# A change to a kernel

A Trainium2 kernel in Tile for eight cores. Each change is traced through the code before it is run; then its result is given, and at the end why.

## The inputs

From the reference program:

~~~python
kernel_name = 'mk_xattn_ffn_d1_seqx_r8_f5a9f1'
~~~

The reference program's inputs, by name, type and shape, before any split over the cores:

~~~text
x: bfloat16 [16, 256, 128]
ctx_1024: bfloat16 [16, 64, 128]
L0_xattn_Wk: bfloat16 [128, 128]
L0_xattn_Wv: bfloat16 [128, 128]
L0_xattn_bv: bfloat16 [128]
L0_xattn_Wq: bfloat16 [128, 128]
L0_xattn_bq: bfloat16 [128]
L0_xattn_Wo: bfloat16 [128, 128]
L0_xattn_bo: bfloat16 [128]
L0_ffn_Wr: bfloat16 [128, 8]
L0_ffn_br: bfloat16 [8]
L0_ffn_W1: bfloat16 [8, 128, 512]
L0_ffn_b1: bfloat16 [8, 512]
L0_ffn_g1: bfloat16 [8, 512]
L0_ffn_be1: bfloat16 [8, 512]
L0_ffn_W2: bfloat16 [8, 512, 128]
L0_ffn_b2: bfloat16 [8, 128]
L0_ffn_g2: bfloat16 [8, 128]
L0_ffn_be2: bfloat16 [8, 128]
~~~

## The kernel

This version passes the check below.

~~~python
import ml_dtypes
import numpy as np
from concourse import mybir
from concourse.libnrt import (
    PhysicalAddress,
    get_dma_mask_from_physical,
    logical_to_physical_core_id,
)
BF = mybir.dt.bfloat16
F16 = mybir.dt.float16
F32 = mybir.dt.float32
U32 = mybir.dt.uint32
AF = mybir.ActivationFunctionType
ALU = mybir.AluOpType
AX = mybir.AxisListType
ET = mybir.EngineType
EPS = 1e-5
CHIP = ("core_a", "core_b", "hbm")
def input_shard_spec():
    return {"x": (CHIP, None, None), "ctx_1024": (CHIP, None, None)}
def _route(arm, src_rank, dst_rank):
    base = arm.logical - arm.logical % 8
    s = logical_to_physical_core_id(base + src_rank, arm.node_id_4, trn_type="TRN2")
    d = logical_to_physical_core_id(base + dst_rank, arm.node_id_4, trn_type="TRN2")
    return PhysicalAddress.from_phys(d, node_id=arm.node_id_4), get_dma_mask_from_physical(s, d)
def kernel(tc, ins, outs):
    nc = tc.nc
    pe, act, dve, pool, sp = nc.tensor, nc.scalar, nc.vector, nc.gpsimd, nc.sync
    W = {k: ins["L0_ffn_" + k] for k in ("Wr", "br", "W1", "b1", "g1", "be1", "W2", "b2", "g2", "be2")}
    A = {k: ins["L0_xattn_" + k] for k in ("Wk", "Wv", "bv", "Wq", "bq", "Wo", "bo")}
    blob = np.zeros((128, 128 * 3 + 12), np.float32)
    eye = np.eye(128, dtype=np.float32)
    blob[:, 0:128] = eye
    blob[:, 128:256] = eye
    blob[127, 128:256] = -1.0
    blob[:, 255] = 0.0
    blob[0, 256 + 127] = 1.0
    for j in range(4):
        blob[j, 384 + j] = 1.0
        blob[j, 388 + j] = -1.0
        blob[4 + j, 388 + j] = 1.0
    cdram = nc.inline_tensor(blob.astype(ml_dtypes.bfloat16), name="consts_bf")
    sb_cm = tc.sbuf_pool(name="sb", bufs=1)
    wk_cm = tc.sbuf_pool(name="wk", bufs=2)
    ps_cm = tc.psum_pool(name="ps", bufs=1)
    with sb_cm as sb, wk_cm as wk, ps_cm as ps:
        def T(shape, dt, name):
            return sb.tile(shape, dt, name=name)
        def PS(tag, shape, dt, name):
            return ps.tile(shape, dt, name=name, tag=tag, bufs={"z": 3, "h": 2, "a": 1, "s": 1, "m": 1}[tag])
        C = T([128, 396], BF, "C")
        X = T([128, 2, 2, 128], BF, "X")
        CTX = T([128, 128], BF, "CTX")
        WK, WQ, WV, WO = (T([128, 128], BF, n) for n in ("WK", "WQ", "WV", "WO"))
        W1 = T([128, 8, 512], BF, "W1")
        W2 = T([128, 8, 4, 128], BF, "W2")
        W1p = T([128, 8, 512], BF, "W1p")
        W2p = T([128, 8, 4, 128], BF, "W2p")
        GBR = T([16, 512], BF, "GBR")
        BQ = T([128, 2], BF, "BQ")
        BO = T([1, 128], BF, "BO")
        BR = T([1, 8], BF, "BR")
        WR = T([128, 8], BF, "WR")
        G2R = T([12, 2, 128], BF, "G2R")
        FR = T([12, 2, 128], BF, "FR")
        B2R = T([8, 2, 128], BF, "B2R")
        ones = T([128, 128], BF, "ones")
        dve.memset(ones[:], 1.0)
        junk = T([128, 512], BF, "junk")
        dve.memset(junk[:], 0.0)
        IH = T([128, 128], F16, "IH")
        IB = T([128, 128], BF, "IB")
        sp.dma_start(out=X[:], in_=ins["x"][:, :, :].rearrange("b (p a) d -> p b a d", a=2))
        act.dma_start(out=WQ[:], in_=A["Wq"][:, :])
        sp.dma_start(out=WK[:], in_=A["Wk"][:, :])
        act.dma_start(out=BQ[:, 0:1], in_=A["bq"][:].rearrange("(p o) -> p o", o=1))
        act.dma_start(out=WO[:], in_=A["Wo"][:, :])
        act.preload_act_table_set("natural_log_exp_and_others")
        sp.dma_start(out=CTX[:], in_=ins["ctx_1024"][:, :, :].rearrange("b c d -> (b c) d"))
        sp.dma_start(out=WV[:], in_=A["Wv"][:, :])
        sp.dma_start(out=C[:], in_=cdram[:, :])
        pool.affine_select(out=IB[:], in_=ones[:], pattern=[[-1, 128]], compare_op=ALU.is_equal, fill=0.0, base=0, channel_multiplier=1)
        pool.affine_select(out=IH[:], in_=ones[:], pattern=[[-1, 128]], compare_op=ALU.is_equal, fill=0.0, base=0, channel_multiplier=1)
        pool.dma_start(out=BO[:], in_=A["bo"][:].rearrange("(o p) -> o p", o=1))
        pool.dma_start(out=BQ[:, 1:2], in_=A["bv"][:].rearrange("(p o) -> p o", o=1))
        pool.dma_start(out=GBR[0:8, :], in_=W["g1"][:, :])
        pool.dma_start(out=GBR[8:16, :], in_=W["be1"][:, :])
        pool.dma_start(out=W1p[127:128, :, :], in_=W["b1"][:, :].rearrange("(o e) f -> o e f", o=1))
        for e in range(0, 8, 2):
            sp.dma_start(out=W1[:, e:e + 2, :], in_=W["W1"][e:e + 2, :, :].rearrange("e d f -> d e f"))
            if e == 2:
                sp.dma_start(out=W2[:, 0:2], in_=W["W2"][0:2, :, :].rearrange("e (f c) d -> f e c d", c=4))
        for e in range(2, 8, 2):
            sp.dma_start(out=W2[:, e:e + 2], in_=W["W2"][e:e + 2, :, :].rearrange("e (f c) d -> f e c d", c=4))
        pool.dma_start(out=WR[:], in_=W["Wr"][:, :])
        pool.dma_start(out=BR[:], in_=W["br"][:].rearrange("(o p) -> o p", o=1))
        pool.memset(B2R[:], 0.0)
        pool.memset(G2R[:], 0.0)
        pool.memset(FR[:], 0.0)
        pool.dma_start(out=B2R[4:8], in_=W["b2"][:, :].rearrange("(g j) d -> j g d", g=2))
        pool.dma_start(out=G2R[0:4], in_=W["g2"][:, :].rearrange("(g j) d -> j g d", g=2))
        pool.dma_start(out=FR[4:8], in_=W["g2"][:, :].rearrange("(g j) d -> j g d", g=2))
        pool.dma_start(out=FR[8:12], in_=W["be2"][:, :].rearrange("(g j) d -> j g d", g=2))
        iota = T([128, 8], F32, "iota")
        pool.iota(iota[:], pattern=[[1, 8]], base=0, channel_multiplier=0, allow_small_or_imprecise_dtypes=True)
        eps1 = T([128, 1], F32, "eps1")
        dve.memset(eps1[:], EPS)
        xaT = T([128, 2, 256], F16, "xaT")
        dve.memset(xaT[:], 1.0)
        xnT = T([128, 4, 128], F16, "xnT")
        dve.memset(xnT[:], 1.0)
        VO = T([128, 2, 2, 128], F16, "VO")
        dve.memset(VO[:], 0.0)
        O512 = T([128, 1], BF, "O512")
        dve.memset(O512[:], 1.0 / 512)
        O128 = T([128, 1], BF, "O128")
        dve.memset(O128[:], 1.0 / 128)
        ONEH = T([1, 128], F16, "ONEH")
        dve.memset(ONEH[:], 1.0)
        jp = PS("z", [128, 512], F32, "jp")
        def warm(n, w=512):
            for _ in range(n):
                pe.matmul(jp[:, 0:w], lhsT=junk[:, 0:128], rhs=junk[:, 0:w], start=True, stop=True)
        XA = T([128, 4, 128], F16, "XA")
        XN = T([128, 4, 128], F16, "XN")
        st1 = T([128, 4, 6], F32, "st1")
        mv1 = T([128, 4, 2], F32, "mv1")
        lv1 = T([128, 4], F32, "lv1")
        rs1 = T([128, 4], F32, "rs1")
        P = T([128, 2, 2, 64], F16, "P")
        psm = T([128, 4], F32, "psm")
        nmx = T([128, 4], F32, "nmx")
        rinv = T([128, 4], F32, "rinv")
        PT = T([128, 2, 128], F16, "PT")
        X2 = T([128, 4, 128], F32, "X2")
        st2 = T([128, 4, 6], F32, "st2")
        mv2 = T([128, 4, 2], F32, "mv2")
        lv2s = T([128, 4], F32, "lv2s")
        rs2 = T([128, 4], F32, "rs2")
        def bn(b, src, st):
            for a in range(2):
                dve.bn_stats(st[:, 2 * b + a, :], src(2 * b + a))
        def ag(b, st, mv):
            for i in (2 * b, 2 * b + 1):
                dve.bn_aggr(mv[:, i, :], st[:, i, :])
        def rstd(b, mv, lv, rs):
            r = slice(2 * b, 2 * b + 2)
            act.activation(lv[:, r], mv[:, r, 1], AF.Ln, bias=eps1[:, 0:1])
            act.activation(rs[:, r], lv[:, r], AF.Exp, scale=-0.5)
        def norm(b, out, src, mv, rs):
            for i in (2 * b, 2 * b + 1):
                dve.tensor_scalar(out[:, i, :], src(i), mv[:, i, 0:1], rs[:, i:i + 1], op0=ALU.subtract, op1=ALU.mult)
        def turn(b, src, dst):
            tp = PS("h", [128, 2, 128], F16, "tp")
            for a in range(2):
                pe.transpose(tp[:, a, :], src[:, 2 * b + a, :], IH[:])
            return lambda: act.copy(dst, tp[0:127, :, :])
        xs = lambda i: X[:, i // 2, i % 2, :]
        x2s = lambda i: X2[:, i, :]
        W1P = {}
        def prep_w1(e, tag="z"):
            w1_p = PS(tag, [128, 512], F32, "w1_p")
            pe.matmul(w1_p[:], lhsT=C[:, 128:256], rhs=W1[:, e, :], start=True, stop=True)
            return lambda: act.copy(W1p[0:127, e, :], w1_p[0:127, :])
        GB = T([128, 8, 4, 2], BF, "GB")
        def prep_gb():
            gb_p = PS("m", [128, 4, 16], BF, "gb_p")
            for c in range(4):
                pe.transpose(gb_p[:, c, :], GBR[:, c::4], IB[0:16, 0:16])
            dve.tensor_copy(GB[:].rearrange("p e c s -> p c s e"), gb_p[:].rearrange("p c (s e) -> p c s e", s=2))
        def prep_w2(e):
            pool.tensor_tensor(W2p[:, e], W2[:, e], GB[:, e, :, 0:1].broadcast_to([128, 4, 128]), op=ALU.mult)
        CDB = T([8, 2, 4, 128], BF, "CDB")
        G2B = T([12, 2, 4, 128], BF, "G2B")
        CDP, CDRP = {}, {}
        def rows_a(g):
            CDP[g] = PS("a", [128, 4, 2], F32, "cd_p")
            for j in range(4):
                for c in range(4):
                    pe.matmul(CDP[g][:, j, :], lhsT=W2[:, 4 * g + j, c, :], rhs=GB[:, 4 * g + j, c, :], start=c == 0, stop=c == 3)
        def rows_b(g):
            CDc = T([128, 2, 4], BF, f"CDc{g}")
            dve.tensor_copy(CDc[:].rearrange("p s j -> p j s"), CDP[g][:])
            CDP[g] = CDc
        def rows_c(g):
            CDRP[g] = PS("a", [8, 128], BF, "cdr_p")
            pe.transpose(CDRP[g][:], CDP[g][:].rearrange("p s j -> p (s j)"), IB[:])
        def rows_d(g):
            CDR = T([8, 1, 128], BF, f"CDR{g}")
            dve.tensor_tensor(CDR[:, 0, :], CDRP[g][:], B2R[:, g, :], op=ALU.add)
            dve.tensor_tensor(CDB[:, g], CDR[:].broadcast_to([8, 4, 128]), C[0:8, 388:392].rearrange("p (j o) -> p j o", o=1).broadcast_to([8, 4, 128]), op=ALU.mult)
        def prep_g2(g):
            pool.tensor_tensor(G2B[:, g], G2R[:, g:g + 1, :].broadcast_to([12, 4, 128]), C[0:12, 384:388].rearrange("p (j o) -> p j o", o=1).broadcast_to([12, 4, 128]), op=ALU.mult)
        WRp = T([128, 8], F16, "WRp")
        def prep_wr():
            wr_p = PS("m", [128, 8], F32, "wr_p")
            pe.matmul(wr_p[:], lhsT=C[:, 128:256], rhs=WR[:], start=True, stop=False)
            pe.matmul(wr_p[:], lhsT=C[0:1, 256:384], rhs=BR[0:1, :], start=False, stop=True)
            dve.tensor_copy(WRp[:], wr_p[:])
        LG = T([128, 4, 8], F32, "LG")
        mx8 = T([128, 4, 8], F32, "mx8")
        ix8 = T([128, 4, 8], U32, "ix8")
        ixf = T([128, 4, 2], F32, "ixf")
        dl = T([128, 4], F32, "dl")
        ex = T([128, 4], F32, "ex")
        gk = T([128, 4, 2], F32, "gk")
        exq = T([128, 4], F32, "exq")
        geq = T([128, 4, 2, 8], F32, "geq")
        gate = T([128, 4, 8], F32, "gate")
        CM = [[T([128, 2, 12], BF, f"CM{b}{g}") for g in range(2)] for b in range(2)]
        def router_a(b):
            r = slice(2 * b, 2 * b + 2)
            lg_p = PS("m", [128, 2, 8], F32, "lg_p")
            for a in range(2):
                pe.matmul(lg_p[:, a, :], lhsT=xnT[:, 2 * b + a, :], rhs=WRp[:], start=True, stop=True)
            dve.tensor_copy(LG[:, r, :], lg_p[:])
            for i in (2 * b, 2 * b + 1):
                dve.max(mx8[:, i, :], LG[:, i, :])
            for i in (2 * b, 2 * b + 1):
                dve.max_index(ix8[:, i, :], mx8[:, i, :], LG[:, i, :])
            dve.tensor_tensor(dl[:, r], mx8[:, r, 1], mx8[:, r, 0], op=ALU.subtract)
            act.activation(ex[:, r], dl[:, r], AF.Exp)
            dve.tensor_copy(ixf[:, r, :], ix8[:, r, 0:2])
        def router_b(b):
            r = slice(2 * b, 2 * b + 2)
            dve.tensor_scalar(exq[:, r], ex[:, r], 1.0, None, op0=ALU.add)
            dve.reciprocal(gk[:, r, 0], exq[:, r])
            dve.tensor_tensor(gk[:, r, 1], gk[:, r, 0], ex[:, r], op=ALU.mult)
            for a in range(2):
                i = 2 * b + a
                for k in range(2):
                    dve.tensor_scalar(geq[:, i, k, :], iota[:], ixf[:, i, k:k + 1], gk[:, i, k:k + 1], op0=ALU.is_equal, op1=ALU.mult)
            dve.tensor_tensor(gate[:, r, :], geq[:, r, 0, :], geq[:, r, 1, :], op=ALU.add)
            for g in range(2):
                dve.tensor_copy(CM[b][g][:, :, 8:12], gate[:, r, 4 * g:4 * g + 4])
        OUT = T([128, 2, 2, 128], BF, "OUT")
        RCV = T([128, 7, 2, 256], BF, "RCV")
        H, HQ, Z, ST, ACC, WW, WWQ, VEE, R1, R2, S2, MSB, PR, GC = ({} for _ in range(14))
        def mm1(i, hc):
            b, e = i // 8, i % 8
            xr = xnT[:, 2 * b:2 * b + 2, :].rearrange("p a t -> p (a t)")
            if hc == 0:
                H[i] = wk.tile([128, 4, 256], BF, name="H", bufs=4)
                HQ[i] = wk.tile([128, 4, 256], BF, name="HQ", bufs=4)
            hp = PS("h", [128, 2, 256], F32, "hp")
            for k in range(2):
                pe.matmul(hp[:, k, :], lhsT=W1p[:, e, 2 * hc + k::4], rhs=xr, start=True, stop=True)
            act.activation(H[i][:, 2 * hc:2 * hc + 2, :], hp[:], AF.Relu)
        def sq(i, hc):
            hs = slice(2 * hc, 2 * hc + 2)
            eng = pool if hc == 0 and i >= 6 and i < 15 else dve
            eng.tensor_tensor(HQ[i][:, hs, :], H[i][:, hs, :], H[i][:, hs, :], op=ALU.mult)
        def mm2(i):
            g, j, e = i // 4, i % 4, i % 8
            if j % 2 == 0:
                Z[g, j // 2] = PS("z", [128, 2, 256], F32, "zt")
            z = Z[g, j // 2]
            for c in range(4):
                pe.matmul(z[:, j % 2, :], lhsT=W2p[:, e, c, :], rhs=H[i][:, c, :], start=c == 0 and j % 2 == 0, stop=False)
        def stat(i):
            g, j = i // 4, i % 4
            if j == 0:
                ST[g] = PS("s", [128, 2, 2, 4], F32, "st")
            for s, src in ((0, H[i]), (1, HQ[i])):
                for t in range(2):
                    for c in ((0, 1, 2, 3) if s == 0 else (2, 3, 0, 1)):
                        pe.matmul(ST[g][:, t, s, j:j + 1], lhsT=src[:, c, 128 * t:128 * t + 128], rhs=O512[:, 0:1], start=c == (0, 2)[s], stop=c == (3, 1)[s])
        def s1a(g):
            st = ST[g]
            MSB[g] = wk.tile([128, 2, 8], BF, name="MSb")
            msq = wk.tile([128, 2, 4], F32, name="msq")
            ve = wk.tile([128, 2, 4], F32, name="ve")
            lv = wk.tile([128, 2, 4], F32, name="lv")
            VEE[g] = wk.tile([128, 2, 4], F32, name="vee")
            m = wk.tile([128, 2, 4], F32, name="m")
            dve.tensor_copy(m[:], st[:, :, 0, :])
            dve.tensor_tensor(msq[:], m[:], m[:], op=ALU.mult)
            dve.scalar_tensor_tensor(ve[:], st[:, :, 1, :], EPS, msq[:], op0=ALU.add, op1=ALU.subtract)
            dve.tensor_scalar(ve[:], ve[:], EPS, None, op0=ALU.max)
            act.activation(lv[:], ve[:], AF.Ln)
            act.activation(MSB[g][:, :, 4:8], lv[:], AF.Exp, scale=0.5)
            dve.tensor_copy(MSB[g][:, :, 0:4], m[:])
            dve.tensor_scalar(VEE[g][:], ve[:], EPS, None, op0=ALU.mult)
        def s1b(g):
            r1_p = PS("m", [8, 2, 128], BF, "r1_p")
            for t in range(2):
                pe.transpose(r1_p[:, t, :], MSB[g][:, t, :], IB[:])
            R1[g] = wk.tile([8, 256], BF, name="R1")
            dve.tensor_copy(R1[g][:], r1_p[:].rearrange("p t d -> p (t d)"))
        def s2a(g, k):
            if k == 0:
                WW[g] = wk.tile([128, 4, 256], BF, name="WW")
                WWQ[g] = wk.tile([128, 4, 256], BF, name="WWQ")
            for j in (2 * k, 2 * k + 1):
                pe.matmul(Z[g, k][:, j % 2, :], lhsT=CDB[:, g % 2, j, :], rhs=R1[g][:], start=False, stop=j % 2 == 1)
            ks = slice(2 * k, 2 * k + 2)
            act.activation(WW[g][:, ks, :], Z[g, k][:], AF.Relu)
            dve.tensor_tensor(WWQ[g][:, ks, :], WW[g][:, ks, :], WW[g][:, ks, :], op=ALU.mult)
        def s2b(g):
            S2[g] = PS("m", [128, 2, 2, 4], F32, "s2")
            for j in range(4):
                for s, src in ((0, WW[g]), (1, WWQ[g])):
                    for t in range(2):
                        pe.matmul(S2[g][:, t, s, j:j + 1], lhsT=src[:, j, 128 * t:128 * t + 128], rhs=O128[:, 0:1], start=True, stop=True)
        LV2, MU2 = {}, {}
        def s2c(g):
            s2 = S2[g]
            msq2 = wk.tile([128, 2, 4], F32, name="msq2")
            v2 = wk.tile([128, 2, 4], F32, name="v2")
            LV2[g] = wk.tile([128, 2, 4], F32, name="lv2")
            MU2[g] = wk.tile([128, 2, 4], F32, name="mu2")
            dve.tensor_copy(MU2[g][:], s2[:, :, 0, :])
            dve.tensor_tensor(msq2[:], MU2[g][:], MU2[g][:], op=ALU.mult)
            dve.tensor_tensor(v2[:], s2[:, :, 1, :], msq2[:], op=ALU.subtract)
            dve.scalar_tensor_tensor(v2[:], v2[:], 0.0, VEE[g][:], op0=ALU.max, op1=ALU.add)
            act.activation(LV2[g][:], v2[:], AF.Ln)
            act.activation(LV2[g][:], LV2[g][:], AF.Exp, scale=-0.5)
        def s2d(g):
            b, gg = g // 2, g % 2
            cm = CM[b][gg]
            gsl = gate[:, 2 * b:2 * b + 2, 4 * gg:4 * gg + 4]
            dve.tensor_tensor(cm[:, :, 0:4], LV2[g][:], gsl, op=ALU.mult)
            dve.scalar_tensor_tensor(cm[:, :, 4:8], cm[:, :, 0:4], -1.0, MU2[g][:], op0=ALU.mult, op1=ALU.mult)
        def s2e(g):
            r2_p = PS("m", [12, 2, 128], BF, "r2_p")
            for t in range(2):
                pe.transpose(r2_p[:, t, :], CM[g // 2][g % 2][:, t, :], IB[:])
            R2[g] = wk.tile([12, 256], BF, name="R2")
            dve.tensor_copy(R2[g][:], r2_p[:].rearrange("p t d -> p (t d)"))
        def s3a(g, k, tag="m"):
            if k == 0:
                PR[g] = wk.tile([128, 4, 256], BF, name="PR")
            gc = PS(tag, [128, 2, 256], F32, "gc")
            for kk in range(2):
                pe.matmul(gc[:, kk, :], lhsT=G2B[:, g % 2, 2 * k + kk, :], rhs=R2[g][:], start=True, stop=True)
            ks = slice(2 * k, 2 * k + 2)
            dve.tensor_tensor(PR[g][:, ks, :], gc[:], WW[g][:, ks, :], op=ALU.mult)
        def s3b(g, k):
            gg, b = g % 2, g // 2
            if k == 0:
                if gg == 0:
                    ACC[b] = PS("a", [128, 2, 128], F32, "acc")
                for t in range(2):
                    pe.matmul(ACC[b][:, t, :], lhsT=R2[g][:, 128 * t:128 * t + 128], rhs=FR[:, gg, :], start=gg == 0 and t == 0, stop=False)
            for t in range(2):
                for j in (2 * k, 2 * k + 1):
                    pe.matmul(ACC[b][:, t, :], lhsT=PR[g][:, j, 128 * t:128 * t + 128], rhs=IB[:], start=False, stop=gg == 1 and j == 3 and t == 1)
            if gg == 1 and k == 1:
                dve.tensor_tensor(OUT[:, b], ACC[b][:], X2[:, 2 * b:2 * b + 2, :], op=ALU.add)
        def nmax(b, t_p):
            dve.tensor_reduce(nmx[:, 2 * b:2 * b + 2], t_p[:], axis=AX.X, op=ALU.max, negate=True)
        def expo(b, t_p):
            for a in range(2):
                i = 2 * b + a
                act.activation(P[:, b, a, :], t_p[:, a, :], AF.Exp, bias=nmx[:, i:i + 1], accum_out=psm[:, i:i + 1])
        def scores(b, tag):
            t_p = PS(tag, [128, 2, 64], F32, "t_p")
            for a in range(2):
                pe.matmul(t_p[:, a, :], lhsT=xaT[:, b, 128 * a:128 * a + 128], rhs=MQ[:, 64 * b:64 * b + 64], start=True, stop=True)
            return t_p
        def ptrans(b):
            pt_p = PS("h", [128, 128], F16, "pt_p")
            pe.transpose(pt_p[:], P[:, b].rearrange("p a k -> p (a k)"), IH[:])
            dve.tensor_copy(PT[:, b, :], pt_p[:])
            dve.reciprocal(rinv[:, 2 * b:2 * b + 2], psm[:, 2 * b:2 * b + 2])
        def attend(b):
            o_p = PS("s", [128, 2, 128], F32, "o_p")
            pe.matmul(o_p[:], lhsT=PT[:, b, :], rhs=VO[:, b], start=True, stop=True)
            for a in range(2):
                i = 2 * b + a
                dve.scalar_tensor_tensor(X2[:, i, :], o_p[:, a, :], rinv[:, i:i + 1], X[:, b, a, :], op0=ALU.mult, op1=ALU.add)
        with tc.manual_schedule(engines={ET.PE, ET.Activation, ET.DVE, ET.Pool}):
            warm(6)
            bn(0, xs, st1)
            ag(0, st1, mv1)
            rstd(0, mv1, lv1, rs1)
            WQC = T([128, 128], F16, "WQC")
            dve.tensor_tensor(WQC[:, 0:127], WQ[:, 0:127], WQ[:, 127:128].broadcast_to([128, 127]), op=ALU.subtract)
            dve.tensor_copy(WQC[:, 127:128], BQ[:, 0:1])
            bn(1, xs, st1)
            cT_p = PS("a", [128, 128], BF, "cT_p")
            pe.transpose(cT_p[:], CTX[:], IB[:])
            gt_p = PS("m", [128, 128], F32, "gt_p")
            pe.matmul(gt_p[:], lhsT=WK[:], rhs=WQC[:], start=True, stop=True)
            wo_p = PS("s", [128, 128], BF, "wo_p")
            pe.transpose(wo_p[:], WO[:], IB[:])
            cdup = T([128, 2, 2, 64], BF, "cdup")
            dve.tensor_copy(cdup[:], cT_p[:].rearrange("p (b o k) -> p b o k", b=2, o=1).broadcast_to([128, 2, 2, 64]))
            GT = T([128, 128], F16, "GT")
            act.mul(GT[:], gt_p[:], float(1.0 / np.sqrt(128.0)))
            woT = T([128, 128], BF, "woT")
            act.copy(woT[:], wo_p[:])
            norm(0, XA, xs, mv1, rs1)
            ag(1, st1, mv1)
            rstd(1, mv1, lv1, rs1)
            m_p = PS("m", [128, 128], F32, "m_p")
            pe.matmul(m_p[:], lhsT=GT[:], rhs=cdup[:, :, 0, :], start=True, stop=True)
            MQ = T([128, 128], F16, "MQ")
            dve.tensor_copy(MQ[:], m_p[:])
            x0 = turn(0, XA, xaT[0:127, 0, :].rearrange("p (a t) -> p a t", a=2))
            x0()
            hv_p = PS("m", [128, 128], F32, "hv_p")
            pe.matmul(hv_p[:], lhsT=WV[:], rhs=woT[:], start=True, stop=True)
            HV = T([128, 128], F16, "HV")
            act.copy(HV[:], hv_p[:])
            norm(1, XA, xs, mv1, rs1)
            t0 = scores(0, "s")
            nmax(0, t0)
            vo_p = PS("a", [128, 2, 128], F32, "vo_p")
            for b in range(2):
                pe.matmul(vo_p[:, b, :], lhsT=BQ[:, 1:2].broadcast_to([128, 128]), rhs=woT[:], start=True, stop=False)
                pe.matmul(vo_p[:, b, :], lhsT=ones[0:1, :], rhs=BO[0:1, :], start=False, stop=False)
                pe.matmul(vo_p[:, b, :], lhsT=cdup[:, b].rearrange("p a k -> p (a k)"), rhs=HV[:], start=False, stop=True)
            expo(0, t0)
            for a in range(2):
                act.copy(VO[64 * a:64 * a + 64, :, a, :], vo_p[64 * a:64 * a + 64, :, :])
            x1 = turn(1, XA, xaT[0:127, 1, :].rearrange("p (a t) -> p a t", a=2))
            x1()
            w0 = prep_w1(0)
            t1 = scores(1, "m")
            nmax(1, t1)
            w0()
            expo(1, t1)
            ptrans(0)
            w1 = prep_w1(1)
            attend(0)
            w1()
            bn(0, x2s, st2)
            ptrans(1)
            ag(0, st2, mv2)
            rstd(0, mv2, lv2s, rs2)
            w2 = prep_w1(2)
            attend(1)
            w2()
            norm(0, XN, x2s, mv2, rs2)
            bn(1, x2s, st2)
            ag(1, st2, mv2)
            rstd(1, mv2, lv2s, rs2)
            w3 = prep_w1(3)
            n0 = turn(0, XN, xnT[0:127, 0:2, :])
            n0()
            w3()
            prep_gb()
            prep_w2(0)
            prep_w2(1)
            norm(1, XN, x2s, mv2, rs2)
            for i in range(16):
                q, r = i // 4, i % 4
                if q >= 1 and r == 1:
                    s1a(q - 1)
                mm1(i, 0)
                sq(i, 0)
                mm1(i, 1)
                if i == 0:
                    n1 = turn(1, XN, xnT[0:127, 2:4, :])
                    n1()
                    prep_wr()
                if i < 4:
                    prep_w1(4 + i, "a")()
                if 2 <= i < 8:
                    prep_w2(i)
                if i in (6, 7):
                    prep_g2(i - 6)
                if i in (4, 6):
                    rows_c(i // 2 - 2)
                    rows_d(i // 2 - 2)
                if i in (1, 3):
                    router_a(i // 2)
                if i in (2, 4):
                    router_b(i // 2 - 1)
                if q >= 1 and r == 2:
                    s2a(q - 1, 0)
                if q >= 1 and r == 3:
                    s2a(q - 1, 1)
                if q >= 2 and r == 0:
                    s2b(q - 2)
                    s2c(q - 2)
                if q >= 2 and r == 1:
                    s3a(q - 2, 0)
                if q >= 2 and r == 2:
                    s3b(q - 2, 1)
                sq(i, 1)
                if q >= 2 and r == 0:
                    s2d(q - 2)
                if i >= 1:
                    mm2(i - 1)
                if q >= 2 and r == 1:
                    s3b(q - 2, 0)
                    s3a(q - 2, 1)
                if i >= 1:
                    stat(i - 1)
                if i in (3, 5):
                    rows_a(i // 2 - 1)
                    rows_b(i // 2 - 1)
                if q >= 1 and r == 1:
                    s1b(q - 1)
                if q >= 2 and r == 0:
                    s2e(q - 2)
            mm2(15)
            s2b(2)
            s2c(2)
            stat(15)
            s2d(2)
            s1a(3)
            s2e(2)
            s1b(3)
            s3a(2, 0)
            s2a(3, 0)
            s3b(2, 0)
            s2a(3, 1)
            s3a(2, 1)
            s2b(3)
            s2c(3)
            s3b(2, 1)
            s2d(3)
            s2e(3)
            s3a(3, 0)
            s3a(3, 1, "h")
            s3b(3, 0)
            s3b(3, 1)
        o = outs[0][:, :, :].rearrange("(r b) (p a) d -> p r b (a d)", b=2, a=2)
        n_in = None
        with tc.collective(replica_groups=[list(range(8))], shared_outs=[RCV[:]], sems=1) as cc:
            (recv,) = cc.sems
            for arm in tc.SwitchCoreId([ET.Pool, ET.SP], n=256):
                rank = arm.logical % 8
                if rank:
                    pa, mask = _route(arm, rank, 0)
                    cc.remote_dma(RCV[:, rank - 1], OUT[:].rearrange("p b a d -> p b (a d)"), remote_sem=recv, pid=pa.pnc, routing_id=pa.rid, dma_engine_mask=mask)
                else:
                    total = sum(_route(arm, r, 0)[1].bit_count() for r in range(1, 8))
                    cc.wait_entry_barrier(synchronizes=[RCV[:]])
                    cc.wait_inc(recv, total, acquire=[RCV[:]])
                    sp.dma_start(out=o[:, 0], in_=OUT[:].rearrange("p b a d -> p b (a d)"))
                    sp.dma_start(out=o[:, 1:8], in_=RCV[:])
~~~

## The check

Each version is built for the chip and then run in the instruction-level simulator with its race detector on. The run must end, and the outputs must be finite and agree with the reference within bounds. A version can fail by a data race, a semaphore race, a deadlock, NaN or inf, wrong values, a read of memory that it has not written, or a refusal by the build. The simulator fills memory that was never written with NaN and refuses most reads of bytes that still belong to an earlier tile. Tile gives a tile its slot at its first write; tiles of one tag take their slots in the order in which the code first writes them, while other ready work may be reordered; a deadlock over slots is found when the kernel is built. The race detector takes semaphore waits and drains, with what follows from them, as order. Queue order serves between TensorE's matmuls and transposes, except in the row-tile case below; on another engine it does not order a compute instruction's write after an earlier compute instruction's read, whatever the distance. It also counts as data races, when nothing orders them, two engines on one PSUM bank and 32-partition quadrant, reads included; two matmuls from different row tiles of one tiling mode into one bank and quadrant; and two Pool instructions in which different Q7 cores both read or both write the same 16 partitions, the cores being counted from each operand's start partition. A wait on an engine's compute instruction covers its earlier compute instructions. Most reads of SBUF or PSUM bytes last written under another tensor's name are refused, padding included.

## Change 1, to the kernel above

~~~diff
--- before.py
+++ after.py
@@ -49,6 +49,7 @@
         def PS(tag, shape, dt, name):
             return ps.tile(shape, dt, name=name, tag=tag, bufs={"z": 3, "h": 2, "a": 1, "s": 1, "m": 1}[tag])
         C = T([128, 396], BF, "C")
+        IB = C[:, 0:128]
         X = T([128, 2, 2, 128], BF, "X")
         CTX = T([128, 128], BF, "CTX")
         WK, WQ, WV, WO = (T([128, 128], BF, n) for n in ("WK", "WQ", "WV", "WO"))
@@ -69,18 +70,15 @@
         junk = T([128, 512], BF, "junk")
         dve.memset(junk[:], 0.0)
         IH = T([128, 128], F16, "IH")
-        IB = T([128, 128], BF, "IB")
         sp.dma_start(out=X[:], in_=ins["x"][:, :, :].rearrange("b (p a) d -> p b a d", a=2))
         act.dma_start(out=WQ[:], in_=A["Wq"][:, :])
-        sp.dma_start(out=WK[:], in_=A["Wk"][:, :])
-        act.dma_start(out=BQ[:, 0:1], in_=A["bq"][:].rearrange("(p o) -> p o", o=1))
-        act.dma_start(out=WO[:], in_=A["Wo"][:, :])
+        sp.dma_start(out=C[:], in_=cdram[:, :])
+        act.dma_start(out=WK[:], in_=A["Wk"][:, :])
         act.preload_act_table_set("natural_log_exp_and_others")
+        sp.dma_start(out=BQ[:, 0:1], in_=A["bq"][:].rearrange("(p o) -> p o", o=1))
         sp.dma_start(out=CTX[:], in_=ins["ctx_1024"][:, :, :].rearrange("b c d -> (b c) d"))
+        sp.dma_start(out=WO[:], in_=A["Wo"][:, :])
         sp.dma_start(out=WV[:], in_=A["Wv"][:, :])
-        sp.dma_start(out=C[:], in_=cdram[:, :])
-        pool.affine_select(out=IB[:], in_=ones[:], pattern=[[-1, 128]], compare_op=ALU.is_equal, fill=0.0, base=0, channel_multiplier=1)
-        pool.affine_select(out=IH[:], in_=ones[:], pattern=[[-1, 128]], compare_op=ALU.is_equal, fill=0.0, base=0, channel_multiplier=1)
         pool.dma_start(out=BO[:], in_=A["bo"][:].rearrange("(o p) -> o p", o=1))
         pool.dma_start(out=BQ[:, 1:2], in_=A["bv"][:].rearrange("(p o) -> p o", o=1))
         pool.dma_start(out=GBR[0:8, :], in_=W["g1"][:, :])
@@ -184,11 +182,11 @@
             CDP[g] = CDc
         def rows_c(g):
             CDRP[g] = PS("a", [8, 128], BF, "cdr_p")
-            pe.transpose(CDRP[g][:], CDP[g][:].rearrange("p s j -> p (s j)"), IB[:])
+            pe.transpose(CDRP[g][:], CDP[g][:].rearrange("p s j -> p (s j)"), IB)
         def rows_d(g):
             CDR = T([8, 1, 128], BF, f"CDR{g}")
             dve.tensor_tensor(CDR[:, 0, :], CDRP[g][:], B2R[:, g, :], op=ALU.add)
-            dve.tensor_tensor(CDB[:, g], CDR[:].broadcast_to([8, 4, 128]), C[0:8, 388:392].rearrange("p (j o) -> p j o", o=1).broadcast_to([8, 4, 128]), op=ALU.mult)
+            pool.tensor_tensor(CDB[:, g], CDR[:].broadcast_to([8, 4, 128]), C[0:8, 388:392].rearrange("p (j o) -> p j o", o=1).broadcast_to([8, 4, 128]), op=ALU.mult)
         def prep_g2(g):
             pool.tensor_tensor(G2B[:, g], G2R[:, g:g + 1, :].broadcast_to([12, 4, 128]), C[0:12, 384:388].rearrange("p (j o) -> p j o", o=1).broadcast_to([12, 4, 128]), op=ALU.mult)
         WRp = T([128, 8], F16, "WRp")
@@ -207,32 +205,36 @@
         exq = T([128, 4], F32, "exq")
         geq = T([128, 4, 2, 8], F32, "geq")
         gate = T([128, 4, 8], F32, "gate")
-        CM = [[T([128, 2, 12], BF, f"CM{b}{g}") for g in range(2)] for b in range(2)]
-        def router_a(b):
-            r = slice(2 * b, 2 * b + 2)
-            lg_p = PS("m", [128, 2, 8], F32, "lg_p")
-            for a in range(2):
-                pe.matmul(lg_p[:, a, :], lhsT=xnT[:, 2 * b + a, :], rhs=WRp[:], start=True, stop=True)
-            dve.tensor_copy(LG[:, r, :], lg_p[:])
-            for i in (2 * b, 2 * b + 1):
-                dve.max(mx8[:, i, :], LG[:, i, :])
-            for i in (2 * b, 2 * b + 1):
-                dve.max_index(ix8[:, i, :], mx8[:, i, :], LG[:, i, :])
-            dve.tensor_tensor(dl[:, r], mx8[:, r, 1], mx8[:, r, 0], op=ALU.subtract)
-            act.activation(ex[:, r], dl[:, r], AF.Exp)
-            dve.tensor_copy(ixf[:, r, :], ix8[:, r, 0:2])
-        def router_b(b):
-            r = slice(2 * b, 2 * b + 2)
-            dve.tensor_scalar(exq[:, r], ex[:, r], 1.0, None, op0=ALU.add)
-            dve.reciprocal(gk[:, r, 0], exq[:, r])
-            dve.tensor_tensor(gk[:, r, 1], gk[:, r, 0], ex[:, r], op=ALU.mult)
-            for a in range(2):
-                i = 2 * b + a
-                for k in range(2):
-                    dve.tensor_scalar(geq[:, i, k, :], iota[:], ixf[:, i, k:k + 1], gk[:, i, k:k + 1], op0=ALU.is_equal, op1=ALU.mult)
-            dve.tensor_tensor(gate[:, r, :], geq[:, r, 0, :], geq[:, r, 1, :], op=ALU.add)
-            for g in range(2):
-                dve.tensor_copy(CM[b][g][:, :, 8:12], gate[:, r, 4 * g:4 * g + 4])
+        CM = T([128, 2, 2, 2, 12], BF, "CM")
+        gte = T([128, 4, 2, 8], F32, "gte")
+        def router(part):
+            if part == 0:
+                lg_p = PS("m", [128, 4, 8], F32, "lg_p")
+                for i in range(4):
+                    pe.matmul(lg_p[:, i, :], lhsT=xnT[:, i, :], rhs=WRp[:], start=True, stop=True)
+                dve.tensor_copy(LG[:], lg_p[:])
+            elif part == 1:
+                for i in range(4):
+                    dve.max(mx8[:, i, :], LG[:, i, :])
+                for i in range(4):
+                    dve.max_index(ix8[:, i, :], mx8[:, i, :], LG[:, i, :])
+                dve.tensor_tensor(dl[:], mx8[:, :, 1], mx8[:, :, 0], op=ALU.subtract)
+                dve.tensor_copy(ixf[:], ix8[:, :, 0:2])
+                act.activation(ex[:], dl[:], AF.Exp)
+            elif part == 2:
+                dve.tensor_tensor(geq[:], iota[:].rearrange("p (a k e) -> p a k e", a=1, k=1).broadcast_to([128, 4, 2, 8]), ixf[:].rearrange("p a (k e) -> p a k e", e=1).broadcast_to([128, 4, 2, 8]), op=ALU.is_equal)
+                dve.tensor_scalar(exq[:], ex[:], 1.0, None, op0=ALU.add)
+            elif part == 3:
+                dve.reciprocal(gk[:, :, 0], exq[:])
+            elif part == 4:
+                dve.tensor_tensor(gk[:, :, 1], gk[:, :, 0], ex[:], op=ALU.mult)
+            elif part == 5:
+                dve.tensor_tensor(gte[:], geq[:], gk[:].rearrange("p a (k e) -> p a k e", e=1).broadcast_to([128, 4, 2, 8]), op=ALU.mult)
+            elif part == 6:
+                dve.tensor_tensor(gate[:], gte[:, :, 0, :], gte[:, :, 1, :], op=ALU.add)
+            else:
+                for g in range(2):
+                    dve.tensor_copy(CM[:, :, g, :, 8:12], gate[:, :, 4 * g:4 * g + 4].rearrange("p (b a) e -> p b a e", b=2))
         OUT = T([128, 2, 2, 128], BF, "OUT")
         RCV = T([128, 7, 2, 256], BF, "RCV")
         H, HQ, Z, ST, ACC, WW, WWQ, VEE, R1, R2, S2, MSB, PR, GC = ({} for _ in range(14))
@@ -284,7 +286,7 @@
         def s1b(g):
             r1_p = PS("m", [8, 2, 128], BF, "r1_p")
             for t in range(2):
-                pe.transpose(r1_p[:, t, :], MSB[g][:, t, :], IB[:])
+                pe.transpose(r1_p[:, t, :], MSB[g][:, t, :], IB)
             R1[g] = wk.tile([8, 256], BF, name="R1")
             dve.tensor_copy(R1[g][:], r1_p[:].rearrange("p t d -> p (t d)"))
         def s2a(g, k):
@@ -317,14 +319,14 @@
             act.activation(LV2[g][:], LV2[g][:], AF.Exp, scale=-0.5)
         def s2d(g):
             b, gg = g // 2, g % 2
-            cm = CM[b][gg]
+            cm = CM[:, b, gg]
             gsl = gate[:, 2 * b:2 * b + 2, 4 * gg:4 * gg + 4]
             dve.tensor_tensor(cm[:, :, 0:4], LV2[g][:], gsl, op=ALU.mult)
             dve.scalar_tensor_tensor(cm[:, :, 4:8], cm[:, :, 0:4], -1.0, MU2[g][:], op0=ALU.mult, op1=ALU.mult)
         def s2e(g):
             r2_p = PS("m", [12, 2, 128], BF, "r2_p")
             for t in range(2):
-                pe.transpose(r2_p[:, t, :], CM[g // 2][g % 2][:, t, :], IB[:])
+                pe.transpose(r2_p[:, t, :], CM[:, g // 2, g % 2, t, :], IB)
             R2[g] = wk.tile([12, 256], BF, name="R2")
             dve.tensor_copy(R2[g][:], r2_p[:].rearrange("p t d -> p (t d)"))
         def s3a(g, k, tag="m"):
@@ -344,7 +346,7 @@
                     pe.matmul(ACC[b][:, t, :], lhsT=R2[g][:, 128 * t:128 * t + 128], rhs=FR[:, gg, :], start=gg == 0 and t == 0, stop=False)
             for t in range(2):
                 for j in (2 * k, 2 * k + 1):
-                    pe.matmul(ACC[b][:, t, :], lhsT=PR[g][:, j, 128 * t:128 * t + 128], rhs=IB[:], start=False, stop=gg == 1 and j == 3 and t == 1)
+                    pe.matmul(ACC[b][:, t, :], lhsT=PR[g][:, j, 128 * t:128 * t + 128], rhs=IB, start=False, stop=gg == 1 and j == 3 and t == 1)
             if gg == 1 and k == 1:
                 dve.tensor_tensor(OUT[:, b], ACC[b][:], X2[:, 2 * b:2 * b + 2, :], op=ALU.add)
         def nmax(b, t_p):
@@ -377,35 +379,36 @@
             WQC = T([128, 128], F16, "WQC")
             dve.tensor_tensor(WQC[:, 0:127], WQ[:, 0:127], WQ[:, 127:128].broadcast_to([128, 127]), op=ALU.subtract)
             dve.tensor_copy(WQC[:, 127:128], BQ[:, 0:1])
-            bn(1, xs, st1)
-            cT_p = PS("a", [128, 128], BF, "cT_p")
-            pe.transpose(cT_p[:], CTX[:], IB[:])
+            dve.tensor_copy(IH[:], IB)
+            dve.bn_stats(st1[:, 2, :], X[:, 1, 0, :])
+            norm(0, XA, xs, mv1, rs1)
             gt_p = PS("m", [128, 128], F32, "gt_p")
             pe.matmul(gt_p[:], lhsT=WK[:], rhs=WQC[:], start=True, stop=True)
+            cT_p = PS("a", [128, 128], BF, "cT_p")
+            pe.transpose(cT_p[:], CTX[:], IB)
             wo_p = PS("s", [128, 128], BF, "wo_p")
-            pe.transpose(wo_p[:], WO[:], IB[:])
-            cdup = T([128, 2, 2, 64], BF, "cdup")
-            dve.tensor_copy(cdup[:], cT_p[:].rearrange("p (b o k) -> p b o k", b=2, o=1).broadcast_to([128, 2, 2, 64]))
+            pe.transpose(wo_p[:], WO[:], IB)
             GT = T([128, 128], F16, "GT")
             act.mul(GT[:], gt_p[:], float(1.0 / np.sqrt(128.0)))
+            cdup = T([128, 2, 2, 64], BF, "cdup")
+            act.copy(cdup[:], cT_p[:].rearrange("p (b o k) -> p b o k", b=2, o=1).broadcast_to([128, 2, 2, 64]))
             woT = T([128, 128], BF, "woT")
             act.copy(woT[:], wo_p[:])
-            norm(0, XA, xs, mv1, rs1)
-            ag(1, st1, mv1)
-            rstd(1, mv1, lv1, rs1)
             m_p = PS("m", [128, 128], F32, "m_p")
             pe.matmul(m_p[:], lhsT=GT[:], rhs=cdup[:, :, 0, :], start=True, stop=True)
+            x0 = turn(0, XA, xaT[0:127, 0, :].rearrange("p (a t) -> p a t", a=2))
+            dve.bn_stats(st1[:, 3, :], X[:, 1, 1, :])
             MQ = T([128, 128], F16, "MQ")
             dve.tensor_copy(MQ[:], m_p[:])
-            x0 = turn(0, XA, xaT[0:127, 0, :].rearrange("p (a t) -> p a t", a=2))
+            ag(1, st1, mv1)
             x0()
+            rstd(1, mv1, lv1, rs1)
+            t0 = scores(0, "s")
+            nmax(0, t0)
             hv_p = PS("m", [128, 128], F32, "hv_p")
             pe.matmul(hv_p[:], lhsT=WV[:], rhs=woT[:], start=True, stop=True)
             HV = T([128, 128], F16, "HV")
             act.copy(HV[:], hv_p[:])
-            norm(1, XA, xs, mv1, rs1)
-            t0 = scores(0, "s")
-            nmax(0, t0)
             vo_p = PS("a", [128, 2, 128], F32, "vo_p")
             for b in range(2):
                 pe.matmul(vo_p[:, b, :], lhsT=BQ[:, 1:2].broadcast_to([128, 128]), rhs=woT[:], start=True, stop=False)
@@ -414,104 +417,101 @@
             expo(0, t0)
             for a in range(2):
                 act.copy(VO[64 * a:64 * a + 64, :, a, :], vo_p[64 * a:64 * a + 64, :, :])
+            norm(1, XA, xs, mv1, rs1)
+            ptrans(0)
             x1 = turn(1, XA, xaT[0:127, 1, :].rearrange("p (a t) -> p a t", a=2))
+            w0 = prep_w1(0)
+            w0()
+            attend(0)
             x1()
-            w0 = prep_w1(0)
+            w1 = prep_w1(1)
+            w1()
+            bn(0, x2s, st2)
+            ag(0, st2, mv2)
+            rstd(0, mv2, lv2s, rs2)
             t1 = scores(1, "m")
             nmax(1, t1)
-            w0()
             expo(1, t1)
-            ptrans(0)
-            w1 = prep_w1(1)
-            attend(0)
-            w1()
-            bn(0, x2s, st2)
-            ptrans(1)
-            ag(0, st2, mv2)
-            rstd(0, mv2, lv2s, rs2)
-            w2 = prep_w1(2)
-            attend(1)
-            w2()
+            warm(3)
             norm(0, XN, x2s, mv2, rs2)
-            bn(1, x2s, st2)
-            ag(1, st2, mv2)
-            rstd(1, mv2, lv2s, rs2)
-            w3 = prep_w1(3)
             n0 = turn(0, XN, xnT[0:127, 0:2, :])
             n0()
-            w3()
+            w2 = prep_w1(2)
+            w2()
             prep_gb()
             prep_w2(0)
             prep_w2(1)
-            norm(1, XN, x2s, mv2, rs2)
-            for i in range(16):
+            warm(2)
+            for i in range(17):
                 q, r = i // 4, i % 4
                 if q >= 1 and r == 1:
                     s1a(q - 1)
-                mm1(i, 0)
-                sq(i, 0)
-                mm1(i, 1)
+                if i < 16:
+                    mm1(i, 0)
+                    sq(i, 0)
                 if i == 0:
+                    ptrans(1)
+                if i < 16:
+                    mm1(i, 1)
+                if i == 0:
+                    attend(1)
+                    bn(1, x2s, st2)
+                    ag(1, st2, mv2)
+                    rstd(1, mv2, lv2s, rs2)
+                if i == 1:
+                    norm(1, XN, x2s, mv2, rs2)
                     n1 = turn(1, XN, xnT[0:127, 2:4, :])
                     n1()
                     prep_wr()
-                if i < 4:
-                    prep_w1(4 + i, "a")()
+                if i < 5:
+                    prep_w1(3 + i, "a")()
                 if 2 <= i < 8:
                     prep_w2(i)
                 if i in (6, 7):
                     prep_g2(i - 6)
+                if i == 2:
+                    router(0)
+                if 3 <= i < 10:
+                    router(i - 2)
                 if i in (4, 6):
                     rows_c(i // 2 - 2)
                     rows_d(i // 2 - 2)
-                if i in (1, 3):
-                    router_a(i // 2)
-                if i in (2, 4):
-                    router_b(i // 2 - 1)
                 if q >= 1 and r == 2:
                     s2a(q - 1, 0)
                 if q >= 1 and r == 3:
+                    s2b(q - 1)
+                    s2c(q - 1)
+                if i < 16:
+                    sq(i, 1)
+                if q >= 1 and r == 2:
                     s2a(q - 1, 1)
                 if q >= 2 and r == 0:
-                    s2b(q - 2)
-                    s2c(q - 2)
-                if q >= 2 and r == 1:
-                    s3a(q - 2, 0)
-                if q >= 2 and r == 2:
-                    s3b(q - 2, 1)
-                sq(i, 1)
-                if q >= 2 and r == 0:
-                    s2d(q - 2)
+                    s2e(q - 2)
                 if i >= 1:
                     mm2(i - 1)
-                if q >= 2 and r == 1:
-                    s3b(q - 2, 0)
-                    s3a(q - 2, 1)
+                if q >= 2 and r == 0:
+                    s3a(q - 2, 0)
                 if i >= 1:
                     stat(i - 1)
+                if q >= 2 and r == 0:
+                    s3a(q - 2, 1)
+                    s3b(q - 2, 0)
+                if q >= 2 and r == 1:
+                    s3b(q - 2, 1)
                 if i in (3, 5):
                     rows_a(i // 2 - 1)
                     rows_b(i // 2 - 1)
                 if q >= 1 and r == 1:
                     s1b(q - 1)
-                if q >= 2 and r == 0:
-                    s2e(q - 2)
-            mm2(15)
-            s2b(2)
-            s2c(2)
-            stat(15)
-            s2d(2)
+                if q >= 1 and r == 3:
+                    s2d(q - 1)
             s1a(3)
-            s2e(2)
+            s3b(2, 1)
             s1b(3)
-            s3a(2, 0)
             s2a(3, 0)
-            s3b(2, 0)
             s2a(3, 1)
-            s3a(2, 1)
             s2b(3)
             s2c(3)
-            s3b(2, 1)
             s2d(3)
             s2e(3)
             s3a(3, 0)
~~~

### Trace

1. Hunks in order.
- `IB` becomes `C[:, 0:128]`; its own tile goes, and both `affine_select` calls go.
- DMAs reorder: `C` moves up on SP, `WK` goes to ACT, `BQ` column 0 and `WO` go to SP.
- `rows_c`, `s1b`, `s2e` and `s3b` pass `IB` as an access pattern. `rows_d` writes `CDB` on Pool.
- `CM` becomes one `[128,2,2,2,12]` tile, `gte` is new, and `router_a/b` become `router(part)` with parts 0 to 7.
- Preamble: `IH` is copied from `IB`; the work of tags a, m, s, h and z is reordered; `warm(3)` and `warm(2)` are added.
- Loop: 17 trips, with `ptrans(1)`, `attend(1)`, `n1`, `prep_w1`, the router and the s2/s3 stages moved.
- Tail: fewer calls after the loop.

2. Is the new `IB` an identity? `blob[:, 0:128] = eye`, and the later edits of `blob` touch column 128 and up. `IB[0:16, 0:16]` in `prep_gb` slices an access pattern again, as `o[:, 0]` does on `o`. `IH` is written by `dve.tensor_copy(IH[:], IB)`, before `turn(0, XA, ...)` reads it. The identity is sound.

3. Is `rows_d` legal on Pool? `CDR` and `C` are SBUF tiles and `CDB` is SBUF. The Trainium skill states that GpSimd cannot access PSUM, and the PSUM read of `CDRP` stays on `dve`. All operands start at partition 0, so each Q7 core keeps its own partitions. The operands are legal.

4. `act.copy(cdup[:], cT_p...)`: ScalarE reads bf16 PSUM and writes `[128,2,2,64]` in SBUF. Input and output have equal shapes. `woT` already uses the same kind of read, which is legal for any dtype.

5. Slots of tag m (one): `gt_p` is read by `act.mul`, `m_p` by the `MQ` copy, `hv_p` by the `HV` copy, `t1` by `nmax(1)` and `expo(1)`, and `gb_p` by `prep_gb`'s copy. Each last reader is issued before the next tile's first write. In the loop come `wr_p` (i=1), `lg_p` (i=2), `r1_p` (i=5), `s2` (i=7, read in `s2c`), then `r2_p` and two `gc` tiles at i=8. Each closes before the next.

6. Tag a (one): `cT_p`, `vo_p`, then `w1_p` at i=0..4 for experts 3..7, `cd_p` at 3 and 5, `cdr_p` at 4 and 6. `ACC[0]` opens at i=8 in `s3b(0, 0)` and ends at i=13 in `s3b(1, 1)`; `ACC[1]` opens at i=16. There is no overlap. Expert 3's weights are prepared at i=0, ahead of `mm1(3,0)`.

7. Tag z (three): `jp` now lives until `warm(2)`, so `w1_p` 0, 1 and 2 share two slots. `w0()` is issued before `prep_w1(2)`, which frees one. `zt` tiles begin at i=1, after `jp`. Tag s: `wo_p`, `t0`, two `o_p`, then `ST[0]` at i=1; `attend(1)` is at i=0. `s1a(0)` at the top of i=5 precedes `stat(4)`. No cycle over slots appears.

8. Tag h (two): at i=0 `hp`, `pt_p`, `hp`; at i=1 `hp`, `hp`, `tp`. Each has its reader right behind it. `xnT[:, 2:4]` is filled at i=1 by `n1()`, while `router(0)` reads all four blocks at i=2 and `mm1(8, 0)` reads later.

9. Question: does each router part run before its consumers? The lines are `if i == 2: router(0)` and `if 3 <= i < 10: router(i - 2)`. The trips give:
- i=3: part 1, writes `mx8`, `ix8`, `dl`, `ixf`, `ex`.
- i=4: part 2, `geq` and `exq`. i=5: part 3, `gk[..0]`.
- i=6: part 4, `gk[..1]`. i=7: part 5, `gte`.
- i=8: part 6, `gate`. i=9: part 7, `CM[..., 8:12]`.
Within the parts each operand is written earlier in the code, and shapes agree at `[128,4,2,8]`.

10. The consumers of `gate` now. `s2d` is called by `if q >= 1 and r == 3: s2d(q - 1)`, so its first trip is q=1, r=3, i=7. There it runs `gsl = gate[:, 0:2, 0:4]` and `dve.tensor_tensor(cm[:, :, 0:4], LV2[g][:], gsl, op=ALU.mult)`. The only writer of `gate` is part 6, at i=8. No memset of `gate` exists. So at i=7 `gate` has no earlier write in the code's order.

11. Could scheduling lift part 6 ahead of `s2d(0)`? Both are DVE instructions inside `tc.manual_schedule(engines={... ET.DVE ...})`. Dependencies are tracked from earlier accesses in code order, so the later write is at most ordered behind the read. Nothing makes the read wait for it.

12. The consumers of `CM`. `if q >= 2 and r == 0: s2e(q - 2)` runs `s2e(0)` at i=8 and transposes `CM[:, 0, 0, t, :]`, all 12 columns. Columns 0:8 come from `s2d(0)`; columns 8:12 come from part 7 at i=9. That is a second read before its write. `s3a(0, 0)` and `s3b(0, 0)` at i=8 then consume `R2[0]`.

13. In the older order `router_b(0)` ran at i=4 and `s2d(0)` at i=8, so the write came first. The move brought `s2d` one trip earlier and stretched the router to i=9. For g=1, `s2d(1)` is at i=11 and `s2e(1)` at i=12, both after i=9, so only group 0 is hit.

14. Remaining: `WW` has two slots; `WW[2]` opens at i=14, after `s3a(0, 1)` at i=8. `PR` opens at 8, 12 and 16, each used up at the following trip or in the tail. `R1`, `VEE` and `LV2` close within a group. In the tail `s1a(3)` follows `stat(15)` at i=16. These are clean.

15. Ranking: the read of `gate` in `s2d(0)` at i=7 comes first and holds on every schedule; the read of `CM` columns 8:12 at i=8 follows it. Since `gate` gets its first write only afterwards, the read meets memory that was never written, or a tile without a slot. NaN spreading from there, or a refusal at build, is the less likely label. The forecast is a read of unwritten memory.

Verdict before the run: it reads memory that it has not written, or goes out of bounds (chance of passing: 3 in 100).

### Result

The version read memory that it had not written, or went out of bounds.

~~~text
concourse.bass_interp.WorkerFailure: Worker process crashed during simulation: 1 (exit code 1), 2 (exit code 1), 3 (exit code 1), 4 (exit code 1), 5 (exit code 1), 6 (exit code 1), 7 (exit code 1), 8 (exit code 1)
Worker 1 raised RuntimeError: Attempt to read data for sbuf tensor gate_204 (id: 65) accessed memory that's uninitialized
(The other workers' errors are in this exception's `raised`, and on stderr.)
~~~

## Trying a fix

Step 10 found it: `gate_204` is the tile `gate`, read by `s2d(0)` before part 6 of `router`. Step 12 names the same slip on `CM`. Parts 1 to 7 must each come one trip earlier; `router(0)` can stay at trip 2, where `xnT` and `WRp` are ready.

~~~diff
--- before.py
+++ after.py
@@ -472,6 +472,6 @@
                 if i == 2:
                     router(0)
-                if 3 <= i < 10:
-                    router(i - 2)
+                if 2 <= i < 9:
+                    router(i - 1)
                 if i in (4, 6):
                     rows_c(i // 2 - 2)
~~~

Part 6 now writes `gate` at trip 7, before `s2d(0)` later in that trip, and part 7 writes `CM` at trip 8, before `s2e(0)`. Part 1 follows part 0 at trip 2, so its inputs exist. No tile or PSUM slot is added, and `lg_p` still closes in part 0. The remaining risk is a second fault in the reordered stages that the crash hid; a recount of slots and first writes shows none. Chance of passing: 88 in 100.

The patched version passed the check.

The run confirms that the moved parts close the read of `gate`, and shows no second fault behind it; the patched version was not run on a chip. It cures the order of the values and keeps the change's stages and the router's parts, with parts 0 and 1 now both at trip 2. "Parts 1 to 7 must each come one trip earlier" is too strict: only part 6 has to precede `s2d(0)` at trip 7, and part 7 `s2e(0)` at trip 8.

## Why change 1 failed

The check refuses most reads of bytes that nobody has written, `s2d(0)`'s read of `gate` among them, and Tile makes a read wait only for writes that come earlier in the code.

Before the change, `router_b(0)` wrote its half of `gate` and columns 8:12 of `CM[0][0]` at i=2, and `s2d(0)` and `s2e(0)` read them at i=8.

A chip would be harmed too, by the code's own order: group 0's coefficients would be formed from leftover SBUF bytes, giving a wrong output (not run).

The trace in hindsight. The forecast was right. Steps 9 and 10 decided it.

Step 13 is false in "In the older order `router_b(0)` ran at i=4": `if i in (2, 4): router_b(i // 2 - 1)` gives `router_b(0)` at i=2 and `router_b(1)` at i=4. The conclusion stands, since both precede i=8.

The second fault, in step 12, is real by the code. The failing run stopped earlier and did not show it. The patched version lacks it, as part 7 runs at i=8 there, ahead of `s2e(0)` in the same trip.

The result agrees with step 11: nothing lifted the write ahead of the read.

To carry over. When a computation is spread over loop trips or its consumer is moved to an earlier trip, write down, for each value that a consumer reads, the trip of the part that writes it and the trip of the read, and check for every group that the write comes first, within a shared trip too.
